# A change to a kernel

A Trainium2 kernel in Tile. Each change is traced through the code before it is run; then its result is given, and at the end why.

## The inputs

From the reference program:

~~~python
kernel_name = 'mk_decoder_postln_d2_seqx_r4_9e67c5'
~~~

The reference program's inputs, by name, type and shape:

~~~text
x: float32 [16, 128, 256]
ctx_1024: float32 [16, 128, 256]
fside_BxSxS2_0: float32 [16, 128, 128]
mask_SxS2_ik0: int32 [128, 128]
L0_attn_gate_norm_w: float32 [256]
L0_attn_gate_w: float32 [8, 256]
L0_attn_shared_gate_w: float32 [1024, 256]
L0_attn_shared_down_w: float32 [256, 512]
L0_attn_expert_gate_w: float32 [8, 1024, 256]
L0_attn_expert_down_w: float32 [8, 256, 512]
L0_xattn_Wq: float32 [256, 256]
L0_xattn_bq: float32 [256]
L0_xattn_Wk: float32 [256, 256]
L0_xattn_bk: float32 [256]
L0_xattn_Wv: float32 [256, 256]
L0_xattn_bv: float32 [256]
L0_xattn_Wo: float32 [256, 256]
L0_xattn_bo: float32 [256]
L0_xattn_distance_scaling: float32 []
L0_ffn_kernel: float32 [256, 256]
L0_ffn_bias: float32 [256]
L0_ffn_a: float32 [256, 16]
L0_ffn_b: float32 [16, 256]
L1_attn_norm_w: float32 [256]
L1_attn_in_proj_w: float32 [256, 1288]
L1_attn_conv_w: float32 [768, 4]
L1_attn_conv_b: float32 [768]
L1_attn_dt_bias: float32 [8]
L1_attn_A_log: float32 [8]
L1_attn_D: float32 [8]
L1_attn_ssm_norm_w: float32 [512]
L1_attn_out_proj_w: float32 [512, 256]
L1_attn_scorer_w1: float32 [256, 64]
L1_attn_scorer_w2: float32 [64, 1]
L1_attn_summ_w: float32 [256, 64]
L1_attn_q_w: float32 [256, 64]
L1_attn_k_w: float32 [64, 64]
L1_attn_v_w: float32 [64, 256]
L1_attn_gate_w: float32 [512, 256]
L1_xattn_W_q: float32 [256, 1024]
L1_xattn_W_k: float32 [256, 1024]
L1_xattn_W_v: float32 [256, 1024]
L1_xattn_W_o: float32 [1024, 256]
L1_ffn_gate_w: float32 [8, 256]
L1_ffn_w_gate: float32 [8, 1024, 256]
L1_ffn_w_up: float32 [8, 1024, 256]
L1_ffn_w_down: float32 [8, 256, 1024]
~~~

## The kernel

This version passes the check below. Parts that the changes do not touch are left out, as marked.

~~~python
from contextlib import ExitStack
from types import SimpleNamespace
import concourse.bass as bass
import concourse.tile as tile
from concourse import mybir
from concourse.masks import make_identity
F32 = mybir.dt.float32
F16 = mybir.dt.float16
BF16 = mybir.dt.bfloat16
I32 = mybir.dt.int32
U32 = mybir.dt.uint32
AF = mybir.ActivationFunctionType
# ... lines 13 to 17 left out
NB = 16
# ... lines 19 to 50 left out
    def new(self, pool, shape, dtype, tag, bufs=None):
        return pool.tile(shape, dtype, name=tag, tag=tag, bufs=bufs)
# ... lines 53 to 75 left out
    def transposed(self, ps, dst, tiles, tag, scale=None):
# ... lines 77 to 86 left out
NE = 8
# ... lines 88 to 92 left out
def stage0(K, early, ahead, late, late_dram, context):
    tc, nc = K.tc, K.nc
    x = K.x
    with ExitStack() as ctx:
        wp = ctx.enter_context(tc.tile_pool(name="s0_w", bufs=3))
        keep = ctx.enter_context(tc.tile_pool(name="s0_keep", bufs=1))
        work = ctx.enter_context(tc.tile_pool(name="s0_work", bufs=2))
        small = ctx.enter_context(tc.tile_pool(name="s0_small", bufs=4))
        dram = ctx.enter_context(tc.tile_pool(name="s0_dram", bufs=1, space=DRAM))
        ps = ctx.enter_context(tc.tile_pool(name="s0_ps", bufs=2, space=PSUM))
# ... lines 103 to 110 left out
        halves = [(what, i) for what in "kv" for i in range(2)]
# ... lines 112 to 124 left out
        xT = []
        for g in range(4):
            t = K.new(wp, [P, KD, 4 * P], F32, "q", bufs=5)
            nc.sync.dma_start(t, K.ins["xT"].rearrange("(k p) n -> p k n", p=P)[:, :, 4 * g * P:4 * (g + 1) * P])
            xT.append(t)
# ... lines 130 to 167 left out
        def weights(e):
# ... lines 169 to 175 left out
            back = K.new(small, [P, 2], F32, "w_back", bufs=10)
            made[e] = (q[0], q[1][:, 0, :].rearrange("p (k n) -> p k n", n=D), back)
# ... lines 178 to 190 left out
            def means():
                nc.vector.tensor_tensor(back, held[e], parts, ALU.mult)
                nc.vector.tensor_scalar(back, back, 1e-5, None, ALU.max)
                nc.vector.reciprocal(s, back)
# ... lines 195 to 230 left out
        def logits(g):
# ... lines 232 to 235 left out
            for k in range(KD):
                nc.tensor.matmul(
                    held["lgT"][32 * g:32 * g + 32, :], gwp[:, k, :], xT[g][:, k, :], start=(k == 0), stop=(k == KD - 1),
# ... lines 239 to 405 left out
        pg, py, sg, h, pt, hT, po = {}, {}, {}, {}, {}, {}, {}
# ... lines 407 to 443 left out
        def turn(n):
            pt[n] = K.new(ps, [P, 4, P], F32, "ps_t")
            for k in range(4):
                nc.tensor.transpose(pt[n][:, k, :], h[n][:, k * P:(k + 1) * P], K.ident)
# ... lines 448 to 477 left out
        def out_of(bank, to, on_vector):
            t = K.new(work, [P, 512], F32, "kv", bufs=3)
# ... lines 480 to 559 left out
        for n in range(2, 9):
            job(n, next, route, None)
# ... lines 562 to 569 left out
        for n in range(N + 3):
# ... lines 571 to 588 left out
            if 0 < n <= N:
                turn(n - 1)
# ... lines 591 to 600 left out
            for f, args in jobs.get(n, ()):
# ... lines 602 to 609 left out
            if n >= 4:
                for tag in ("ps_k", "ps_g") if n + 2 >= N else ("ps_k",):
                    held["tag"] = tag
                    b = next(made_banks, None)
# ... lines 614 to 617 left out
        assert next(made_banks, None) is None
# ... lines 619 to 652 left out
        K.load(pool, n, [P, KD, D], rearr="(k p) n -> p k n", p=P)
# ... lines 654 to 656 left out
        K.load(pool, n, [P, KD], rearr="(k p) -> p k", p=P) for n in ("l0x_bq", "l0x_bk", "l0x_bv")
# ... lines 658 to 662 left out
def stage1(K, w, w2, ctxT, room, after_experts):
    tc, nc = K.tc, K.nc
    x = K.x
    with ExitStack() as ctx:
        keep = ctx.enter_context(tc.tile_pool(name="s1_keep", bufs=1))
        grp = ctx.enter_context(tc.tile_pool(name="s1_grp", bufs=2))
        work = ctx.enter_context(tc.tile_pool(name="s1_work", bufs=2))
        small = ctx.enter_context(tc.tile_pool(name="s1_small", bufs=4))
        ps = ctx.enter_context(tc.tile_pool(name="s1_ps", bufs=4, space=PSUM))
# ... lines 672 to 712 left out
        s, pss, m, pt, ts, qT, xT = {}, {}, {}, {}, {}, {}, {}
        t, tT, pd, ri, po, oT, py, r, mv, rs, yT = ({} for _ in range(11))
# ... lines 715 to 730 left out
        def turn(g):
            xT[g] = K.new(grp, [P, KD, 512], F32, "xT")
            for k in range(KD):
                px = K.new(ps, [P, 512], F32, "ps_m")
                for i in range(4):
                    nc.tensor.transpose(px[:, i * P:(i + 1) * P], x[4 * g + i][:, k * P:(k + 1) * P], K.ident)
                yield px, xT[g][:, k, :], None
        def queries(g, c):
# ... lines 739 to 741 left out
            for k in range(KD):
                nc.tensor.matmul(pq, w.q[:, k, c * P:(c + 1) * P], xT[g][:, k, :], start=(k == 0), stop=(k == 1))
# ... lines 744 to 893 left out
        out_of(list(turn(0)))
        values(2)
        for c in range(KD):
            out_of(queries(0, c))
# ... lines 898 to 902 left out
        for n in range(NB + 4):
# ... lines 904 to 940 left out
            if prev:
                exp(n - 1, 1, range(6, 8))
                sums = added(n - 1)
                next(sums)
# ... lines 945 to 961 left out
            if prev:
                next(sums)
                next(sums)
                next(sums, None)
# ... lines 966 to 975 left out
            if g < 3 and i == 1:
                banks = list(turn(g + 1))
            elif g < 3 and i > 1:
                banks = list(queries(g + 1, i - 2))
# ... lines 980 to 1007 left out
SH = 8
# ... lines 1009 to 1014 left out
SLOTS = 50
# ... lines 1016 to 1055 left out
def ssm(K, w, m):
    tc, nc = K.tc, K.nc
    x = K.x
    with ExitStack() as ctx:
        grp = ctx.enter_context(tc.tile_pool(name="s3_grp", bufs=2))
        work = ctx.enter_context(tc.tile_pool(name="s3_work", bufs=2))
        small = ctx.enter_context(tc.tile_pool(name="s3_small", bufs=2))
        ps = ctx.enter_context(tc.tile_pool(name="s3_ps", bufs=2, space=PSUM))
# ... lines 1064 to 1099 left out
        W = [P, NB, SH]
        dt = K.new(grp, W, F32, "dt", bufs=1)
        da = K.new(grp, W, F32, "da", bufs=1)
        def steps():
# ... lines 1104 to 1117 left out
            v = K.new(small, W, F32, "v", bufs=1)
# ... lines 1119 to 1123 left out
            e = K.new(small, W, F32, "e", bufs=1)
            nc.scalar.activation(e, v, AF.Abs)
            nc.scalar.activation(e, e, AF.Exp, scale=-1.0)
            u = K.new(small, W, F32, "u", bufs=1)
            nc.vector.tensor_scalar(u, e, 1.0, None, ALU.add)
            lost = K.new(small, W, F32, "lost", bufs=1)
# ... lines 1130 to 1136 left out
            nc.vector.tensor_tensor(da, dt, w.a.unsqueeze(1).to_broadcast(W), ALU.mult)
# ... lines 1138 to 1229 left out
        def ranked(g):
            mine = slice(4 * g, 4 * g + 4)
            W = [P, 4, P]
            diag = K.new(work, W, F32, "acc")
            nc.vector.tensor_tensor(
                diag, K.ident.unsqueeze(1).to_broadcast(W), m.score[:, mine].unsqueeze(2).to_broadcast(W), ALU.mult,
            )
            prow = K.new(ps, W, F32, "ps_m", bufs=3)
# ... lines 1238 to 1244 left out
        def counted(g):
            mine = slice(4 * g, 4 * g + 4)
            W = [P, 4, P]
# ... lines 1248 to 1251 left out
            nc.vector.tensor_tensor(
                own, m.row[:, mine, :], m.key[:, mine].unsqueeze(2).to_broadcast(W), ALU.is_equal,
            )
            nc.vector.tensor_tensor(own, own, K.lower.unsqueeze(1).to_broadcast(W), ALU.mult)
# ... lines 1256 to 1278 left out
        for n in range(NB + 3):
# ... lines 1280 to 1301 left out
            if n > 2 and (n - 3) % 4 == 3:
                ranked((n - 3) // 4)
                for k in {6: (0,), 10: (1,), 18: (2, 3)}.get(n, ()):
                    counted(k)
def memory(K, w, m, kv):
    tc, nc = K.tc, K.nc
    x = K.x
    with ExitStack() as ctx:
        one = ctx.enter_context(tc.tile_pool(name="s3m_one", bufs=1, side="right"))
        work = ctx.enter_context(tc.tile_pool(name="s3m_work", bufs=2, side="right"))
        small = ctx.enter_context(tc.tile_pool(name="s3m_small", bufs=4, side="right"))
        ps = ctx.enter_context(tc.tile_pool(name="s3m_ps", bufs=2, space=PSUM))
        ctx.enter_context(tc.manual_schedule(engines={mybir.EngineType.PE}))
        parts = kv.parts(kv.ahead)
        def meanwhile(n):
            for _ in range(n):
                next(parts, None)
# ... lines 1319 to 1326 left out
        W = [P, NB // 2, SLOTS]
        for i in range(2):
            mine = slice(i * NB // 2, (i + 1) * NB // 2)
            ph = pick[:, mine, :]
            nc.vector.tensor_tensor(
                ph, iota.unsqueeze(1).to_broadcast(W), rank[:, mine].unsqueeze(2).to_broadcast(W), ALU.is_equal,
            )
            nc.vector.tensor_tensor(ph, ph, valid[:, mine].unsqueeze(2).to_broadcast(W), ALU.mult)
# ... lines 1335 to 1347 left out
        nc.tensor.matmul(ptot, K.ones, sums, start=True, stop=True)
# ... lines 1349 to 1352 left out
        some = K.new(small, [P, 1], F32, "some")
        nc.vector.tensor_scalar(some, count, 0.0, 0.5, ALU.is_gt, ALU.mult)
        nc.vector.tensor_tensor(cond, cond, some, ALU.mult)
# ... lines 1356 to 1363 left out
        H = [P, 8, SLOTS]
        for i in range(2):
            ph = prob[:, 8 * i:8 * i + 8, :]
            pl = K.new(ps, H, F32, "ps_m")
# ... lines 1368 to 1370 left out
            nc.vector.tensor_tensor(ph, pl, off.unsqueeze(1).to_broadcast(H), ALU.add)
            t = K.new(small, [P, 8], F32, "sm")
            nc.vector.tensor_reduce(t, ph, AX.X, ALU.max)
            nc.vector.tensor_tensor(ph, ph, t.unsqueeze(2).to_broadcast(H), ALU.subtract)
# ... lines 1375 to 1378 left out
            nc.vector.tensor_tensor(ph, ph, t.unsqueeze(2).to_broadcast(H), ALU.mult)
# ... lines 1380 to 1409 left out
        kv.rest = parts
# ... lines 1411 to 1430 left out
class Early4:
    def __init__(self, K, pool):
        self.K = K
        self.k, self.v = (
            {i: K.new(pool, [P, 4 * 2 * P], F32, f"{t}{i}") for i in range(2 * Context4.ahead, NB)} for t in "kv"
        )
    def banks(self, what, half, w, ctxT, new):
        nc, G = self.K.nc, Context4.G
        for g in range(Context4.ahead, NB // G):
            for i in range(2):
                b = G * g + i
                bank = new()
                if what == "k":
                    to = self.k[2 * g + half][:, 512 * i:512 * i + 512]
                    for j in range(2):
                        at = slice((2 * i + j) * P, (2 * i + j + 1) * P)
                        for k in range(KD):
                            nc.tensor.matmul(
                                bank[:, 2 * P * j:2 * P * (j + 1)], w[:, k, at], ctxT[:, k, G * g * P:G * (g + 1) * P],
# ... lines 1450 to 1458 left out
class Context4:
    G = 2
    ahead = 3
    def __init__(self, K, w, ctxT, ring, ps, early):
        self.K, self.w, self.ctxT, self.ring, self.ps, self.early = K, w, ctxT, ring, ps, early
# ... lines 1464 to 1472 left out
    def project(self, dst, wt, src, scale):
        K, nc = self.K, self.K.nc
        for c in range(0, NC, 2):
            pq = K.new(self.ps, [P, 2, self.G * P], F32, "ps_m")
# ... lines 1477 to 1486 left out
    def keys(self, g):
        n = self.G * P
# ... lines 1489 to 1491 left out
        K, nc = self.K, self.K.nc
# ... lines 1493 to 1503 left out
    def parts(self, pairs):
        for g in range(pairs):
            yield from self.keys(g)
            for i in range(self.G):
                yield from self.values(self.G * g + i)
def all_of(parts):
    for _ in parts:
        pass
def stage4(K, w, kv, r5, res):
    tc, nc = K.tc, K.nc
    x = K.x
    with ExitStack() as ctx:
        keep = ctx.enter_context(tc.tile_pool(name="s4_keep", bufs=1))
        grp = ctx.enter_context(tc.tile_pool(name="s4_grp", bufs=2))
        work = ctx.enter_context(tc.tile_pool(name="s4_work", bufs=2))
        small = ctx.enter_context(tc.tile_pool(name="s4_small", bufs=4))
        ps = ctx.enter_context(tc.tile_pool(name="s4_ps", bufs=2, space=PSUM))
# ... lines 1521 to 1524 left out
        G = kv.G
        xT, qT, s, m, t, pt, po, oT, py, r, mv, rs = ({} for _ in range(12))
        kT, v = kv.kT, kv.v
        def turn(g):
            xT[g] = K.new(grp, [P, KD, G * P], F32, "xT", bufs=1)
            px = K.new(kv.ps, [P, KD, G * P], F32, "ps_m")
            for k in range(KD):
                for i in range(G):
                    nc.tensor.transpose(px[:, k, i * P:(i + 1) * P], x[G * g + i][:, k * P:(k + 1) * P], K.ident)
            nc.scalar.copy(xT[g], px)
        def queries(g):
            qT[g] = [K.new(grp, [P, 4, 2 * P], F32, f"qT{j}") for j in range(2)]
            yield from kv.project(qT[g], w.q, xT[g], HK ** -0.5)
        def half(b, j):
            return s[b][:, 8 * j:8 * j + 8, :]
        def scores(b, j):
            g, at = divmod(b, G)
            mine = slice(at * P, at * P + P)
            if j == 0:
                s[b] = K.new(work, [P, NH, P], F32, "s")
            pss = K.new(ps, [P, 2, 4, P], F32, "ps_s")
            for c in range(4):
                for i in range(2):
                    rows = slice(64 * i, 64 * i + 64)
                    nc.tensor.matmul(
                        pss[:, i, c, :], qT[g][j][rows, c, mine], kT[g][j][rows, c, mine], start=True, stop=True,
                    )
            nc.vector.tensor_tensor(
                half(b, j), pss.rearrange("p r c k -> p (r c) k"), hide.unsqueeze(1).to_broadcast([P, 8, P]), ALU.add,
            )
            m[j] = K.new(small, [P, 8], F32, f"m{j}", bufs=2)
            nc.vector.tensor_reduce(m[j], half(b, j), AX.X, ALU.max, negate=True)
            t[j] = K.new(small, [P, 8], F32, f"t{j}", bufs=2)
        def exp(b, j, which):
            for i in which:
                at = half(b, j)[:, i, :]
                nc.scalar.activation(at, at, AF.Exp, bias=m[j][:, i:i + 1], accum_out=t[j][:, i:i + 1])
        def weighted(b, j):
            nc.vector.reciprocal(t[j], t[j])
            nc.gpsimd.tensor_tensor(half(b, j), half(b, j), t[j].unsqueeze(2).to_broadcast([P, 8, P]), ALU.mult)
        def turn_weights(b, i):
            pt[i] = K.new(ps, [P, 4, P], F32, "ps_t")
            for j in range(4):
                nc.tensor.transpose(pt[i][:, j, :], s[b][:, 4 * i + j, :], K.ident)
        def turned(b, i):
            (nc.vector.tensor_copy if i % 2 else nc.scalar.copy)(s[b][:, 4 * i:4 * i + 4, :], pt[i])
        def attend4(b, j):
            if j == 0:
                oT[b] = K.new(work, [P, NC, P], F32, "oT")
            po[j] = K.new(ps, [P, 4, P], F32, "ps_t")
            for c in range(4):
                for i in range(2):
                    nc.tensor.matmul(
                        po[j][64 * i:64 * i + 64, c, :], v[b][:, 2 * (4 * j + c) + i, :], s[b][:, 8 * j + 4 * i + c, :],
                        start=True, stop=True,
                    )
            nc.scalar.copy(oT[b][:, 4 * j:4 * j + 4, :], po[j])
        def product(b):
            py[b] = K.new(kv.ps, [P, D], F32, "ps_m")
            for c in range(NC):
                nc.tensor.matmul(py[b], oT[b][:, c, :], w.o[c // 4][:, c % 4, :], start=(c == 0), stop=(c == NC - 1))
        def residual(b):
            r[b] = K.new(work, [P, D], F32, "r")
            nc.vector.tensor_tensor(r[b], x[b], py[b], ALU.add)
            st = K.new(small, [P, 6], F32, "ln_st")
            nc.vector.bn_stats(st, r[b])
            mv[b] = K.new(small, [P, 2], F32, "ln_mv")
            nc.vector.bn_aggr(mv[b], st)
            rs[b] = K.new(small, [P, 1], F32, "ln_rs")
            K.rsqrt(small, rs[b], mv[b][:, 1:2], 1.0, 1e-5, "ln_t")
        def normed(b):
            nc.vector.tensor_scalar(x[b], r[b], mv[b][:, 0:1], rs[b], ALU.subtract, ALU.mult)
        asked = {}
        def some(held, at, make, n):
            if at not in held:
                held[at] = make(at)
            for _ in range(n):
                next(held[at])
                yield
        def fillers(n):
            if n < 2:
                for _ in range((3, 100)[n]):
# ... lines 1607 to 1615 stand in the diff
            if i == 0:
                hid.append(K.new(work, [P, NH, P], F32, "s").rearrange("p (c t) q -> p c (t q)", t=2))
            pss = K.new(ps, [P, 2, 2, H * TOK], F32, "ps_s")
            res.hidden(
                first, 0, range(2 * i, 2 * i + 2), slice(0, H * TOK), pss[:, 0], pss[:, 1], hid[0][:, 2 * i:2 * i + 2, :],
            )
        def first_down(g):
            pss = K.new(ps, [P, 2, 4, P], F32, "ps_s").rearrange("p i c q -> p (i c q)")
            y = K.new(work, [P, D], F32, "y5")
            res.down(first, 0, g, pss[:, :D], y, lambda c: hid[0][:, c, g * P:(g + 1) * P])
        hid = []
        turn(0)
        for _ in queries(0):
            pass
        turn(1)
        for n in range(NB):
            old, last = n > 0, n > 1
            g, i = divmod(n, G)
            parts = fillers(n)
            scores(n, 0)
            exp(n, 0, range(8))
# ... lines 1637 to 1651 stand in the diff
            exp(n, 1, range(0, 3))
            if old:
                turn_weights(n - 1, 0)
                turned(n - 1, 0)
            next(parts, None)
            if n in (11, 12):
                next(early)
            exp(n, 1, range(3, 6))
            if old:
                turn_weights(n - 1, 1)
# ... lines 1662 to 1667 stand in the diff
            exp(n, 1, range(6, 8))
            if old:
                turn_weights(n - 1, 2)
                turned(n - 1, 2)
            next(parts, None)
            if old:
# ... lines 1674 to 1679 stand in the diff
            all_of(parts)
            if old:
                attend4(n - 1, 1)
            if n == 12:
                next(early)
            if i == 1 and g + kv.ahead < NB // G:
                kv.fetch_keys(g + kv.ahead)
            if old and n - 1 + G * kv.ahead < NB:
                kv.fetch_values(n - 1 + G * kv.ahead)
            if n == 13:
                first = load5(
                    K, 0, lambda i, shape: K.new(kv.ring, [P, 4, 2 * P], F32, "ring").rearrange("p c n -> p (c n)")
                    if len(shape) == 2 else K.new(kv.ring, [P, 4, 2 * P], F32, "ring"),
                )
        b = NB - 1
        turn_weights(b, 0)
        turned(b, 0)
        product(b - 1)
        residual(b - 1)
        turn_weights(b, 1)
        turned(b, 1)
        r5.turn(b - 2, small, kv.ps)
        turn_weights(b, 2)
        turned(b, 2)
        normed(b - 1)
        first_hidden(0)
        turn_weights(b, 3)
        turned(b, 3)
        r5.gauge(b - 2, kv.ps)
        attend4(b, 0)
        r5.turn(b - 1, small, kv.ps)
        attend4(b, 1)
        first_hidden(1)
        product(b)
        residual(b)
        first_hidden(2)
        normed(b)
        r5.turn(b, small, kv.ps)
        r5.gauge(b - 1, kv.ps)
        r5.gauge(b, kv.ps)
        next(late)
        next(late)
        first_hidden(3)
        for _ in range(5):
            next(late)
        first_down(0)
# ... lines 1726 to 1732 stand in the diff
def load5(K, e, tile):
    w = SimpleNamespace()
    w.gate, w.up, w.down = [], [], []
    for i, (n, dst) in enumerate((("l1f_gateT", w.gate), ("l1f_upT", w.up))):
        for k in range(KD):
            t = tile(2 * i + k, [P, FI])
            K.nc.sync.dma_start(t, K.ins[n][e][k * P:(k + 1) * P, :])
            dst.append(t)
    for i in range(2):
        t = tile(4 + i, [P, 4, D])
        K.nc.sync.dma_start(t, K.ins["l1f_downT"][e].rearrange("(k p) n -> p k n", p=P)[:, 4 * i:4 * i + 4, :])
        w.down.append(t)
    return w
class Routes:
    def __init__(self, K, pool):
        self.K = K
        self.gw = K.load(pool, "l1f_gate_wT", [P, KD, NE], rearr="(k p) e -> p k e", p=P)
# ... lines 1750 to 1756 stand in the diff
        for k in range(KD):
            nc.tensor.transpose(pt[:, k, :], K.x[b][:, k * P:(k + 1) * P], K.ident)
        self.xT[b] = K.new(work, [P, KD, P], F32, "xT5", bufs=2)
        nc.scalar.copy(self.xT[b], pt)
    def gauge(self, b, ps):
        K, nc = self.K, self.K.nc
        pa = K.new(ps, [P, NE], F32, "ps_m")
        for k in range(KD):
            nc.tensor.matmul(pa, self.xT[b][:, k, :], self.gw[:, k, :], start=(k == 0), stop=(k == KD - 1))
        nc.vector.tensor_copy(self.aff[:, b, :], pa)
    def choose(self, a, e, work, ps):
        K, nc = self.K, self.K.nc
        n = (e - a) * NE
        aff = self.aff[:, a:e, :]
        W = [P, e - a, NE]
        t = K.new(work, W[:2], F32, f"sm{a}", bufs=2)
        nc.vector.tensor_reduce(t, aff, AX.X, ALU.max)
        nc.vector.tensor_tensor(aff, aff, t.unsqueeze(2).to_broadcast(W), ALU.subtract)
        nc.scalar.activation(aff, aff, AF.Exp)
        yield
        t = K.new(work, W[:2], F32, f"sm{a}", bufs=2)
        nc.vector.tensor_reduce(t, aff, AX.X, ALU.add)
        nc.vector.reciprocal(t, t)
        nc.vector.tensor_tensor(aff, aff, t.unsqueeze(2).to_broadcast(W), ALU.mult)
        yield
        pt = K.new(ps, [n, P], F32, "ps_m")
        nc.tensor.transpose(pt, aff.rearrange("p b e -> p (b e)"), K.ident)
        left = K.new(work, [P, P], F32, "left5", bufs=1)[:n]
        nc.vector.tensor_copy(left, pt)
        for _ in range(TOK // 8):
            yield
            best = K.new(work, [P, 8], F32, "best5", bufs=2)[:n]
            nc.vector.max(best, left)
            nc.vector.match_replace(left, best, left, -1.0)
        sel = K.new(work, [P, P], F32, "sel5", bufs=1)[:n]
        nc.vector.tensor_scalar(sel, left, 0.0, None, ALU.is_lt)
        nc.vector.tensor_tensor_scan(left, K.ones[:n, :], sel, 0.0, ALU.mult, ALU.add)
        nc.vector.tensor_tensor(left, left, sel, ALU.mult)
        nc.vector.tensor_scalar(left, left, 1.0, None, ALU.subtract)
        yield
        pt = K.new(ps, [P, n], F32, "ps_m")
        nc.tensor.transpose(pt, left, K.ident[:n, :n])
# ... lines 1799 to 1813 stand in the diff
        nc.scalar.copy(self.xin[:, :, :, b * TOK:(b + 1) * TOK], pg)
    def ways(self, g, work, ps, ring):
        K, nc = self.K, self.K.nc
        back = K.new(ring, [P, 4, 2 * P], F32, "half", bufs=4).rearrange("p i (j t) -> p i j t", j=2)
        self.back.append(back)
        for i in range(0, 4, 2):
            pb = K.new(ps, [P, 2, 2, P], F32, "ps_m")
            for j in range(2):
                b = 4 * g + i + j
                gated = K.new(work, [P, NE, TOK], F32, "gated", bufs=2)
                nc.gpsimd.tensor_tensor(
                    gated, self.hot(b, work), self.aff[:, b, :].unsqueeze(2).to_broadcast([P, NE, TOK]), ALU.mult,
                )
                for k in range(2):
                    nc.tensor.transpose(
                        pb[:, j, k, :], gated[:, 4 * k:4 * k + 4, :].rearrange("p e t -> p (e t)"), K.ident,
                    )
            nc.vector.tensor_copy(back[:, i:i + 2, :, :], pb)
class Results:
    def __init__(self, K, r, ring):
        self.K, self.r, self.ring = K, r, ring
    def hidden(self, w, e, chunks, cols, pg, pu, h):
        nc = self.K.nc
        for m, ps in ((w.gate, pg), (w.up, pu)):
            for j, c in enumerate(chunks):
                for k in range(KD):
                    nc.tensor.matmul(
                        ps[:, j, :], m[k][:, c * P:(c + 1) * P], self.r.xin[:, k, e, cols],
                        start=(k == 0), stop=(k == KD - 1),
                    )
        nc.scalar.activation(h, pg, AF.Silu)
        nc.vector.tensor_tensor(h, h, pu, ALU.mult)
    def down(self, w, e, g, pd, y, rows):
        K, nc = self.K, self.K.nc
        for c in range(FI // P):
            nc.tensor.matmul(pd, rows(c), w.down[c // 4][:, c % 4, :], start=(c == 0), stop=(c == FI // P - 1))
        nc.scalar.copy(y, pd)
        if e % 4 == 0:
            if g == 0:
                self.y = []
            self.y.append(K.new(self.ring, [P, 4, D], F32, "ring"))
        at = slice(e % 4 * TOK, e % 4 * TOK + TOK)
        for i in range(4):
            nc.sync.dma_start(self.y[g][at, i, :], y[i * TOK:i * TOK + TOK, :])
def stage5(K, r, res, wp, first, out, ring):
    tc, nc = K.tc, K.nc
    x = K.x
    with ExitStack() as ctx:
        work = ctx.enter_context(tc.tile_pool(name="s5_work", bufs=2))
        small = ctx.enter_context(tc.tile_pool(name="s5_small", bufs=4))
        ps = ctx.enter_context(tc.tile_pool(name="s5_ps", bufs=2, space=PSUM))
        def tile_of(i, shape):
            return K.new(wp, shape, F32, f"w5_{i}")
        weights = [first, load5(K, 1, tile_of)]
        for e in range(NE):
            w = weights[e]
            hid = []
            n = 2 if e == 0 else 1
            wide = NB * TOK // n
            for c in range(0, FI // P, n):
                pg, pu = (K.new(ps, [P, n, wide], F32, t) for t in ("ps_g", "ps_m"))
                h = K.new(work, [P, n, wide], F32, "h", bufs=12)
                res.hidden(w, e, range(c, c + n), slice(NB * TOK - wide, NB * TOK), pg, pu, h)
                hid += [h[:, j, :] for j in range(n)]
            if e + 2 < NE:
                weights.append(load5(K, e + 2, tile_of))
            for g in range(4 - 4 // n, 4):
                y = K.new(work, [P, D], F32, "y", bufs=4)
                at = (g - 4 + 4 // n) * P
                res.down(w, e, g, K.new(ps, [P, D], F32, "ps_y"), y, lambda c: hid[c][:, at:at + P])
            if e == 0:
                for g in range(4):
                    r.ways(g, small, ps, ring)
            if e % 4 < 3:
                continue
            for b in range(NB):
                g, i = divmod(b, 4)
                po = K.new(ps, [P, D], F32, "ps_o")
                nc.tensor.matmul(po, r.back[g][:, i, e // 4, :], res.y[g][:, i, :], start=True, stop=True)
                nc.vector.tensor_tensor(x[b], x[b], po, ALU.add)
# ... lines 1894 to 1897 left out
def decoder(tc, ins, out):
    with ExitStack() as ctx:
        K = Kernel(tc, ins, ctx)
        def pool(stack, name, **kw):
            return stack.enter_context(tc.tile_pool(name=name, **{"bufs": 1, **kw}))
        with ExitStack() as until4:
# ... lines 1904 to 1926 left out
            def between():
# ... lines 1928 to 1930 left out
                w.kv = Context4(K, w.four, w.ctxT, ring, ps, context)
                return w.kv
            with until3:
                stage3(K, w.three, between)
            r5 = Routes(K, pool(ctx, "routes"))
            res = Results(K, r5, w.kv.ring)
            first = stage4(K, w.four, w.kv, r5, res)
        p5 = pool(ctx, "w_5", bufs=2)
        stage5(K, r5, res, p5, first, out, w.kv.ring)
def layout(inputs):
# ... lines 1941 to 1945 left out
    a = {
        "x": i["x"],
        "xT": T(i["x"].reshape(tokens, D)),
# ... lines 1949 to 1991 left out
~~~

## The check

Each version is built for the chip and then run in the instruction-level simulator with its race detector on. The run must end, and the outputs must be finite and agree with the reference within bounds. A version can fail by a data race, a semaphore race, a deadlock, NaN or inf, wrong values, a read of memory that it has not written, or a refusal by the build. The simulator fills memory that was never written with NaN and refuses most reads of bytes that still belong to an earlier tile. Tile gives a tile its slot at its first write; tiles of one tag take their slots in the order in which the code first writes them, while other ready work may be reordered; a deadlock over slots is found when the kernel is built.

## Change 1, to the kernel above

~~~diff
--- before.py
+++ after.py
@@ -1607,9 +1607,10 @@
                     if next(kv.rest, kv) is kv:
                         break
                     yield
-            for b in {13: (0, 1), 14: (2, 3, 4, 5), 15: (6, 7)}.get(n, ()):
+            for b in taken.get(n, ()):
                 r5.take(b, small, kv.ps)
                 yield
+        taken = {13: (0, 1), 14: (2, 3, 4, 5), 15: (6, 7)}
         H = NB // 2
         early, late = r5.choose(0, H, small, kv.ps), r5.choose(H, NB, small, kv.ps)
         def first_hidden(i):
@@ -1637,15 +1638,14 @@
             if last:
                 product(n - 2)
                 residual(n - 2)
+            for b in taken.get(n, ()):
+                r5.want(b, small)
             scores(n, 1)
-            if g + 1 < NB // G:
-                all_of(some(asked, g + 1, queries, 2))
+            more = some(asked, g + 1, queries, 2) if g + 1 < NB // G else iter(())
             if last:
                 normed(n - 2)
             if n > 2:
                 r5.turn(n - 3, small, kv.ps)
-            if i == 1 and g + 2 < NB // G:
-                turn(g + 2)
             if n in (11, 12, 13):
                 next(early, None)
             weighted(n, 0)
@@ -1662,6 +1662,7 @@
                 turned(n - 1, 1)
             if n > 2:
                 r5.gauge(n - 3, kv.ps)
+            next(more, None)
             next(parts, None)
             if n in (11, 12):
                 next(early)
@@ -1674,6 +1675,9 @@
                 turn_weights(n - 1, 3)
                 turned(n - 1, 3)
             weighted(n, 1)
+            all_of(more)
+            if i == 1 and g + 2 < NB // G:
+                turn(g + 2)
             next(parts, None)
             if old:
                 attend4(n - 1, 0)
@@ -1726,7 +1730,10 @@
         first_down(1)
         all_of(late)
         for b in range(H, NB):
-            r5.take(b, small, kv.ps)
+            r5.want(b, small)
+            if b > H:
+                r5.take(b - 1, small, kv.ps)
+        r5.take(NB - 1, small, kv.ps)
     return first
 TOK = 32
 FI = 1024
@@ -1750,7 +1757,7 @@
         self.aff = K.new(pool, [P, NB, NE], F32, "aff")
         self.pos = K.new(pool, [P, NB, NE], F32, "pos")
         self.xin = K.new(pool, [P, KD, NE, NB * TOK], F32, "xin")
-        self.xT, self.back = {}, []
+        self.xT, self.back, self.hots = {}, [], {}
     def turn(self, b, work, ps):
         K, nc = self.K, self.K.nc
         pt = K.new(ps, [P, KD, P], F32, "ps_m")
@@ -1799,15 +1806,17 @@
         nc.vector.tensor_copy(self.pos[:, a:e, :].rearrange("p b e -> p (b e)"), pt)
     def hot(self, b, pool):
         K, W = self.K, [P, NE, TOK]
-        hot = K.new(pool, W, F32, "hot", bufs=2)
+        hot = K.new(pool, W, F32, "hot", bufs=4)
         K.nc.vector.tensor_tensor(
             hot, K.iota[:, :TOK].unsqueeze(1).to_broadcast(W), self.pos[:, b, :].unsqueeze(2).to_broadcast(W),
             ALU.is_equal,
         )
         return hot
+    def want(self, b, work):
+        self.hots[b] = self.hot(b, work)
     def take(self, b, work, ps):
         K, nc = self.K, self.K.nc
-        hot = self.hot(b, work)
+        hot = self.hots.pop(b)
         pg = K.new(ps, [P, KD, NE, TOK], F32, "ps_m")
         for k in range(KD):
             nc.tensor.matmul(pg[:, k, :, :], K.x[b][:, k * P:(k + 1) * P], hot, start=True, stop=True)
~~~

### Trace

1. The diff, in order.
- `fillers`: the literal dict becomes `taken`, bound just after the function. Takes are still made when `parts` is advanced.
- Loop, before `scores(n, 1)`: new `r5.want(b, small)` for each b in `taken.get(n, ())`. It touches tag "hot" and reads `pos` and `K.iota`.
- Loop: `all_of(some(asked, g + 1, queries, 2))` becomes a lazy `more`, advanced once after the gauge and finished after `weighted(n, 1)`. It touches `qT`, `xT` and tag "ps_m".
- Loop: `turn(g + 2)` moves down, behind `all_of(more)`. It touches "xT" with `bufs=1` and "ps_m".
- Tail: `want(b)` runs one ahead of `take(b - 1)` for b 8 to 15, then a last take.
- `Routes`: new dict `hots`; "hot" goes from 2 to 4 slots; `want` stores a tile and `take` pops it.

2. New names. `taken` is assigned before the loop makes `fillers(0)`, and a generator body looks it up only when it is advanced. `self.hots` is set in the constructor. `iter(())` works with `next(more, None)` and with `all_of`. These close.

3. Lazy queries. `some` makes two advances per call of the filler, and each is followed by a yield. `next(more, None)` does the first, and `all_of(more)` does the second and ends. Over n = 2g and n = 2g+1 that is four advances of `queries(g + 1)`, as before. `project` steps `range(0, NC, 2)`; its body is left out, but the number of advances is unchanged. At n = 0, `queries(1)` starts and reads `xT[1]`, made by `turn(1)` before the loop. At n = 1 the fourth advance is traced, and only then `turn(2)`.

4. Does `turn(g + 2)` take the only "xT" slot while `queries(g + 1)` still has reads to come? At n = 1 `all_of(more)` stands directly above `if i == 1 and g + 2 < NB // G:`, so every advance that the loop makes precedes the new first write. `qT[2]` starts at n = 2, after `turn(2)`. `scores(2, 0)` needs `qT[1]`, complete at n = 1. At n = 13, g = 6: `queries(7)` is finished and g + 2 = 8 is not below 8, so there is no turn. This closes.

5. Slots of "hot". n = 13 writes two and takes two through `fillers(13)`, drained by `all_of(parts)`. n = 14 writes four (b 2 to 5), with the earlier two already having their readers in the code. n = 15 writes two. In the tail `want(9)` stands before `take(8)`, so at most two are live. Four slots suffice. A slot holds 8 × 32 × 4 = 1024 bytes per partition, so the growth is 2 KiB in `small`, and the same in the pool that `ways` uses. The growth is small and the total cannot be formed from the printed lines.

6. Operand of `want`: a VectorE compare of SBUF `iota` with SBUF `pos`, output SBUF fp32. The instruction itself is the same as before; only its place moved. So who writes `self.pos[:, b, :]` before the new read? The only printed writer is the last line of `choose`: `nc.vector.tensor_copy(self.pos[:, a:e, :].rearrange("p b e -> p (b e)"), pt)`. The constructor merely allocates `pos`, with no memset.

7. Count the advances of `early = r5.choose(0, H, ...)` needed to reach that line. There is one yield after the Exp, one after the softmax multiply, `TOK // 8` = 4 yields at the heads of the loop passes, and one after the subtract of 1.0. That is seven yields. The eighth advance runs the transpose and the copy into `pos`, then the generator ends.

8. Count the advances made.
- n = 11: `next(early, None)` before `weighted(n, 0)`, one `next(early)` after the first `next(parts, None)`, one after the second. Total 3.
- n = 12: the same three, plus `if n == 12: next(early)` near the end of the body. Total 7.
- n = 13: `if n in (11, 12, 13): next(early, None)`. This is number 8. The default `None` there fits a generator that ends on this call.

So `pos[:, 0:8]` is written during n = 13, at that line and no earlier.

9. Where does `want` stand in n = 13? The order of the changed body is: `scores(13, 0)`, `exp(13, 0, ...)`, `product(11)`, `residual(11)`, then `for b in taken.get(n, ()): r5.want(b, small)`, then `scores(13, 1)`, `more`, `normed(11)`, `r5.turn(10, ...)`, and only then `next(early, None)`. `taken[13]` is `(0, 1)`. So `want(0)` and `want(1)` emit compares reading `pos[:, 0, :]` and `pos[:, 1, :]` after seven advances, before the eighth is traced.

10. Could the scheduler repair that by moving the copy ahead? Tile derives its dependencies from the traced order: a read traced before a write makes the write wait for the read, not the reverse. The copy into `pos` is then a later write. Could another writer have filled `pos`? `late` covers columns 8 to 15 and is first advanced after the loop. `gauge` writes `aff`, not `pos`. The bytes of `pos[:, 0:2, :]` therefore have no writer before the compares.

11. In the version before the change, `take` called `hot` inside `fillers(13)`, whose first advance follows `next(early, None)`, so the old read came after the write. The hoist separates the two the wrong way round.

12. Remaining wants. At n = 14 and 15, b 2 to 7 read `pos` after the n = 13 copy; these are sound. In the tail, `all_of(late)` precedes `want(8)` to `want(15)`, so that half is written. `take` pops only b that were wanted: 0, 1 at n = 13, 2 to 5 at n = 14, 6, 7 at n = 15, then 8 to 15. No missing key.

13. Weighing. The lazy queries, the moved `turn`, the slots and the tail all close. One fault is certain on every schedule: at n = 13 the compares for b = 0 and 1 read `pos` before its first write. `pos` is not merely stale; it has never been written, and a tile has its slot only from its first write. Wrong values or NaN would only follow if that read were allowed through, so the read itself is met first. The forecast is a read of unwritten memory.

Verdict before the run: it reads memory that it has not written, or goes out of bounds (chance of passing: 3 in 100).

### Result

The version read memory that it had not written, or went out of bounds.

~~~text
RuntimeError: Attempt to read data for sbuf tensor pos_7422 (id: 1331) accessed memory that's potentially conflicting with
  - mT_6563 (line 52, 
~~~

## Trying a fix

Step 9 found it: `want(0)` and `want(1)` at n = 13 precede the eighth `next(early, None)`. The message's `pos_7422` (id 1331) is `pos`; unwritten, its bytes still belong to `mT_6563`, created through line 52, `new`. The list is cut there.

~~~diff
--- before.py
+++ after.py
@@ -1639,6 +1639,4 @@
                 product(n - 2)
                 residual(n - 2)
-            for b in taken.get(n, ()):
-                r5.want(b, small)
             scores(n, 1)
             more = some(asked, g + 1, queries, 2) if g + 1 < NB // G else iter(())
@@ -1649,4 +1647,6 @@
             if n in (11, 12, 13):
                 next(early, None)
+            for b in taken.get(n, ()):
+                r5.want(b, small)
             weighted(n, 0)
             exp(n, 1, range(0, 3))
~~~

The eighth advance now writes `pos[:, 0:8, :]` before `want(0)` reads it, and every `want` still precedes the first `next(parts, None)` that can take its tile. At most four "hot" tiles are live, so the slots suffice. The tail already follows `all_of(late)`. The remaining risk is a second fault in the delayed queries or the moved `turn`, whose "ps_m" use rests partly on left-out lines; it seems small. Chance of passing: 88 in 100.

The patched version passed the check.

The run confirms the moved wants on the simulator; the patched version was not run on a chip. The patch cures the fault, but gives up the place ahead of `scores(n, 1)` at n = 14 and 15 too, where step 12 found it sound. An eighth advance at the end of n = 12 would also put the write ahead of `want(0)`; it was not run. "still belong" is firmer than the message's "potentially conflicting".

## Why change 1 failed

The rule is the checker's: it refuses most reads of bytes that still belong to an earlier tile, this VectorE compare's read of `pos` among them. Before the change, `take` called `hot` inside `fillers`, behind the write.

A chip would likely be harmed: the Trainium skill's page "PSUM — Partial Sum Buffer" calls VectorE's queue strict FIFO, and the copy waits for the compare traced before it (step 10), so the compare would use stale bytes and a wrong selection would feed `xin` (not run).

The trace in hindsight. The forecast was right, by the right cause. Steps 7 to 9 decided it, and their counts hold. Step 3 rested on the left-out body of `project`, and step 5 left the space total unformed; the patched version keeps the lazy queries, the moved `turn` and four "hot" slots, so those doubts close for the simulator. Step 13's unwritten `pos` appears in the message as a conflict with an earlier tile. The trace named no second fault, and the run of the patched version showed none.

To carry over. When a read is hoisted out of a generator or filler, count the advances of the generator that writes its operand and place the read after the advance that reaches the write, checking the first trip that uses it.
